# A change to a kernel

A Trainium2 kernel in Tile for eight cores. Each change is traced through the code before it is run; then its result is given, and at the end why.

## The inputs

From the reference program:

~~~python
kernel_name = 'mk_audio_tower_d1_tok_audfeat1024_r4_69e794'
~~~

The reference program's inputs, by name, type and shape, before any split over the cores:

~~~text
x: bfloat16 [32, 750, 256]
L0_tok_h0: bfloat16 [8]
L0_attn_Wk: bfloat16 [256, 256]
L0_attn_Wr: bfloat16 [256, 256]
L0_attn_Wo: bfloat16 [256, 256]
L0_attn_time_decay: bfloat16 [256]
L0_attn_time_first: bfloat16 [256]
L0_ffn_router_w: bfloat16 [256, 8]
L0_ffn_router_b: bfloat16 [8]
L0_ffn_W1: bfloat16 [8, 256, 1024]
L0_ffn_b1: bfloat16 [8, 1024]
L0_ffn_W2: bfloat16 [8, 1024, 256]
L0_ffn_b2: bfloat16 [8, 256]
~~~

## The kernel

This version passes the check below.

~~~python
import contextlib
from concourse import mybir
import concourse.bass as bass
from concourse.replica_groups import get_cc_xor_peer_info
F32 = mybir.dt.float32
BF = mybir.dt.bfloat16
I32 = mybir.dt.int32
U32 = mybir.dt.uint32
AF = mybir.ActivationFunctionType
OP = mybir.AluOpType
AX = mybir.AxisListType
NEG = -1e38
EPS = 1e-5
NOV = 5
KB = 2
NG = 4
NA = 3
NST = 2
P = 128
ZROW = P * (8 + NOV)
TW = 37
WW = 128 + TW + 128
def input_shard_spec():
    return {"x": (("core_a", "core_b", "hbm"), None, None)}
def kernel(tc, ins, outs):
    nc = tc.nc
    x, out = ins["x"], outs[0]
    V, S, G, T = nc.vector, nc.scalar, nc.gpsimd, nc.tensor
    stt = V.scalar_tensor_tensor
    with contextlib.ExitStack() as es:
        cst = es.enter_context(tc.sbuf_pool(name="cst", bufs=1))
        wk = es.enter_context(tc.sbuf_pool(name="wk", bufs=2))
        ps = es.enter_context(tc.psum_pool(name="ps", bufs=1))
        dr = es.enter_context(tc.tile_pool(name="dr", bufs=1, space=bass.MemoryType.DRAM))
        def psum(tag, shape, dt=F32, bufs=2):
            return ps.tile(shape, dt, tag=tag, name=tag, bufs=bufs)
        def sb(name, shape, dt=F32):
            return cst.tile(shape, dt, name=name)
        def tmp(name, shape, dt=F32, bufs=2):
            return wk.tile(shape, dt, tag=name, name=name, bufs=bufs)
        S.add_instruction(mybir.InstLoadActFuncSet(name=nc.get_next_instruction_name(), act_func_set_id=6))
        h0b = sb("h0b", [P, 8], BF)
        nc.sync.dma_start(out=h0b[:], in_=ins["L0_tok_h0"][None, :].to_broadcast([P, 8]))
        xs = sb("xs", [P, 4, 6, 256], BF)
        def load_x(eng, b):
            eng.dma_start(out=xs[:, b, 0:5, :], in_=x[b, 0:640, :].rearrange("(k p) c -> p k c", p=P))
            eng.dma_start(out=xs[0:110, b, 5, :], in_=x[b, 640:750, :])
        load_x(nc.scalar, 0)
        load_x(nc.sync, 1)
        wnat = sb("wnat", [P, 3, 2, 256], BF)
        for i, n in enumerate(["L0_attn_Wk", "L0_attn_Wr", "L0_attn_Wo"]):
            (nc.scalar if i == 0 else nc.sync).dma_start(out=wnat[:, i], in_=ins[n][:, :].rearrange("(k p) c -> p k c", p=P))
        tdn = sb("tdn", [4, P], BF)
        for i, n in enumerate(["L0_attn_time_decay", "L0_attn_time_first"]):
            nc.scalar.dma_start(out=tdn[2 * i:2 * i + 2, :], in_=ins[n].rearrange("(k p) -> k p", p=P))
        load_x(nc.sync, 2)
        load_x(nc.sync, 3)
        rw = sb("rw", [P, 2, 8], BF)
        nc.sync.dma_start(out=rw[:], in_=ins["L0_ffn_router_w"][:, :].rearrange("(k p) e -> p k e", p=P))
        rb = sb("rb", [P, 8], BF)
        nc.sync.dma_start(out=rb[:], in_=ins["L0_ffn_router_b"][None, :].to_broadcast([P, 8]))
        b1n = sb("b1n", [64, P], BF)
        nc.sync.dma_start(out=b1n[:], in_=ins["L0_ffn_b1"][:, :].rearrange("e (k p) -> (e k) p", p=P))
        b2 = sb("b2", [8, 256], BF)
        nc.sync.dma_start(out=b2[:], in_=ins["L0_ffn_b2"][:, :])
        w1 = sb("w1", [P, 8, 2, 1024], BF)
        w2 = sb("w2", [P, 8, 8, 256], BF)
        for e in range(8):
            nc.sync.dma_start(out=w2[:, e], in_=ins["L0_ffn_W2"][e].rearrange("(k p) d -> p k d", p=P))
        for e in range(8):
            nc.sync.dma_start(out=w1[:, e], in_=ins["L0_ffn_W1"][e].rearrange("(k p) f -> p k f", p=P))
        every1 = sb("every", [P, 8, 3, 256], BF)
        V.memset(every1[:, 0:4], 0.0)
        zero = sb("zero", [P, 512], BF)
        V.memset(zero[:], 0.0)
        acc_ps = [[psum("h", [P, 2, 256], bufs=4) for _ in range(2)] for _ in range(2)]
        for _ in range(3):
            for t in acc_ps[0] + acc_ps[1]:
                T.matmul(t[:], lhsT=zero[:, 0:P], rhs=zero[:], start=True, stop=True, skip_group_check=True)
        eq = sb("eq", [P, TW, 22], BF)
        G.memset(eq[:], 1.0)
        G.affine_select(out=eq[:], in_=eq[:], compare_op=OP.is_equal, fill=0.0, base=18,
                        pattern=[[-4, TW], [-1, 22]], channel_multiplier=1)
        ident = sb("ident", [P, P], BF)
        G.memset(ident[:], 1.0)
        G.affine_select(out=ident[:], in_=ident[:], compare_op=OP.is_equal, fill=0.0, base=0,
                        pattern=[[-1, P]], channel_multiplier=1)
        hpad = sb("hpad", [P, 36])
        V.memset(hpad[:], 0.0)
        wide = sb("wide", [P, 3, WW], BF)
        G.memset(wide[:, :, 0:128], 0.0)
        G.memset(wide[:, :, 128 + 29:WW], 0.0)
        V.tensor_copy(hpad[:, 14:22], h0b[:])
        prod = sb("prod", [P, 22, 8])
        hrev = sb("hrev", [P, 8])
        V.tensor_copy(hrev[:], h0b[:, ::-1])
        hsh = bass.AP(tensor=hpad[:].tensor, offset=hpad[:].offset, ap=[list(hpad[:].ap[0]), [1, 22], [2, 8]])
        V.tensor_tensor(out=prod[:], in0=hsh, in1=hrev[:, None, :].to_broadcast([P, 22, 8]), op=OP.mult)
        gt_ = sb("gt_", [P, 7, 22], BF)
        with nc.allow_low_precision("conv taps go to bf16"):
            def taps(k, a, b):
                V.tensor_reduce(out=gt_[:, k], in_=prod[:, :, a:b], axis=AX.X, op=OP.add)
            taps(0, 0, 8)
            tp = sb("tp", [P, TW, 22], BF)
            V.tensor_tensor(out=tp[:], in0=eq[:], in1=gt_[:, 0:1, :].to_broadcast([P, TW, 22]), op=OP.mult)
            V.tensor_reduce(out=wide[:, 1, 128:128 + TW], in_=tp[:], axis=AX.X, op=OP.add)
            V.tensor_copy(wide[:, 0, 131:128 + TW], wide[:, 1, 131:128 + TW])
            V.tensor_copy(wide[:, 2, 128:128 + 29], wide[:, 1, 128:128 + 29])
            for k, col, w_, rng in ((0, 0, 0, ((0, 2), (0, 4), (0, 6))), (1, 29, 2, ((2, 8), (4, 8), (6, 8)))):
                for m, (a, b) in enumerate(rng):
                    taps(1 + 3 * k + m, a, b)
                tq = sb(f"tq{k}", [P, 3, 22], BF)
                V.tensor_tensor(out=tq[:], in0=eq[:, col:col + 3, :], in1=gt_[:, 1 + 3 * k:4 + 3 * k], op=OP.mult)
                V.tensor_reduce(out=wide[:, w_, 128 + col:131 + col], in_=tq[:], axis=AX.X, op=OP.add)
        wT = sb("wT", [P, 4, 2, 256], BF)
        for i in range(3):
            pt = psum("H", [P, 2, 2, P], BF)
            for a in range(2):
                for b in range(2):
                    T.transpose(pt[:, b, a], wnat[:, i, a, b * P:(b + 1) * P], ident[:])
            S.copy(wT[:, i].rearrange("p b (a q) -> p b a q", a=2), pt[:])
            if i == 0:
                V.tensor_scalar(out=wT[:, 3].rearrange("p b (a q) -> p b a q", a=2), in0=pt[:], scalar1=-1.0, scalar2=None, op0=OP.mult)
        pt = psum("mm", [P, 4], BF, 1)
        T.transpose(pt[:], tdn[:], ident[0:4, 0:4])
        tdu = sb("tdu", [P, 4])
        S.copy(tdu[:], pt[:])
        w = sb("w", [P, 2])
        uw = sb("uw", [P, 2])
        S.activation(w[:], tdu[:, 0:2], AF.Exp)
        V.tensor_scalar(out=w[:], in0=w[:], scalar1=-1.0, scalar2=None, op0=OP.mult)
        V.tensor_add(uw[:], w[:], tdu[:, 2:4])
        w3 = sb("w3", [P, 3, 2], BF)
        wrest = sb("wrest", [P, 2])
        V.tensor_copy(w3[:, 0], w[:])
        V.tensor_sub(wrest[:], w[:], w3[:, 0])
        V.tensor_copy(w3[:, 1], wrest[:])
        V.tensor_sub(wrest[:], wrest[:], w3[:, 1])
        V.tensor_copy(w3[:, 2], wrest[:])
        wrow = sb("wrow", [3, 2, P], BF)
        pt = psum("mm", [3, 2, P], BF, 1)
        for ht in range(2):
            T.transpose(pt[:, ht], w3[:, :, ht], ident[:])
        S.copy(wrow[:], pt[:])
        ones3 = sb("ones3", [3, 2, 191], BF)
        G.memset(ones3[:], 1.0)
        nuw = sb("nuw", [P, 2])
        V.tensor_scalar(out=nuw[:], in0=uw[:], scalar1=-1.0, scalar2=None, op0=OP.mult)
        zf = sb("zf", [P, 1])
        V.memset(zf[:], 0.0)
        epst = sb("epst", [P, 1])
        V.memset(epst[:], EPS)
        axs, bxs = [], []
        for hf in range(2):
            for lst, nm, v, dt in ((axs, "ax", 0.0, BF), (bxs, "bx", 0.0, BF)):
                t = sb(f"{nm}{hf}", [P, 2, 2, 194], dt)
                G.memset(t[:, :, :, 0:1], v)
                lst.append(t)
        iota1 = sb("iota1", [P, P], BF)
        G.iota(iota1[:], pattern=[[1, P]], base=1, channel_multiplier=0, allow_small_or_imprecise_dtypes=True)
        iota8 = sb("iota8", [P, 8])
        G.iota(iota8[:], pattern=[[1, 8]], base=0, channel_multiplier=0, allow_small_or_imprecise_dtypes=True)
        rowb = sb("rowb", [P, 8])
        G.iota(rowb[:, 0:NA], pattern=[[P, NA]], base=-1, channel_multiplier=0, allow_small_or_imprecise_dtypes=True)
        G.iota(rowb[:, NA:8], pattern=[[P, 8 - NA]], base=(NA + NOV) * P - 1, channel_multiplier=0, allow_small_or_imprecise_dtypes=True)
        ones = sb("ones", [P, P], BF)
        G.memset(ones[:], 1.0)
        tri = sb("tri", [P, P], BF)
        G.affine_select(out=tri[:], in_=ones[:], compare_op=OP.is_gt, fill=0.0, base=0,
                        pattern=[[1, P]], channel_multiplier=-1)
        jcol = sb("jcol", [P, NOV, 8])
        G.iota(jcol[:], pattern=[[1, NOV], [0, 8]], base=0, channel_multiplier=0, allow_small_or_imprecise_dtypes=True)
        b1f = sb("b1f", [P, 8, 8])
        nb1 = sb("nb1", [P, 8, 8])
        b1m = sb("b1m", [P, 8, 4, 8], BF)
        b2c = sb("b2c", [8, 256], BF)
        G.memset(b1m[:], 0.0)
        pt = psum("mm", [P, 64], BF, 1)
        T.transpose(pt[:], b1n[:], ident[0:64, 0:64])
        S.copy(b1f[:].rearrange("p e k -> p (e k)"), pt[:])
        G.tensor_scalar(out=nb1[:], in0=b1f[:], scalar1=-1.0, scalar2=None, op0=OP.mult)
        for e in range(8):
            G.tensor_copy(b1m[:, e, :, e], b1f[:, e, 0:4])
        def bias_setup():
            pc = psum("H", [8, 256])
            for e in range(8):
                for f in range(4):
                    T.matmul(pc[:], lhsT=b1m[:, e, f, :], rhs=w2[:, e, f, :], start=e == 0 and f == 0, stop=e == 7 and f == 3)
            V.tensor_add(b2c[:], pc[:], b2[:])
        WIN = [
            [(0, kb, 0) for kb in (1, 2, 3, 0)],
            [(0, 3, 128), (0, 4, 128), (1, 1, -64), (1, 0, -64), (0, 5, 128)],
            [(1, kb, 64) for kb in range(1, 6)],
        ]
        def mma(dst, lhsT, rhs):
            T.matmul(dst, lhsT=lhsT, rhs=rhs, start=False, stop=True, skip_group_check=True)
        def conv(hf, dst, i):
            for b, kb, t0 in WIN[i]:
                K = 110 if kb == 5 else P
                off = 128 + t0 - 32 * kb
                mma(dst, wide[0:K, 0 if kb == 0 else (2 if kb == 5 else 1), off:off + 128], xs[0:K, 2 * hf + b, kb, :])
        last = {}
        def layernorm(hp):
            st = tmp("st", [P, 3, 6])
            mv = tmp("mv", [P, 3, 2])
            for i in range(3):
                V.bn_stats(out=st[:, i], in_=hp[i])
                V.bn_aggr(out=mv[:, i], in_=st[:, i])
            rs = tmp("rs", [P, 3])
            S.activation(rs[:], mv[:, :, 1], AF.Ln, bias=epst[:])
            S.activation(rs[:], rs[:], AF.Exp, scale=-0.5)
            nm = tmp("nm", [P, 3])
            stt(out=nm[:], in0=mv[:, :, 0], scalar=-1.0, in1=rs[:], op0=OP.mult, op1=OP.mult)
            xn = [tmp(f"xn{i}", [P, 256], BF) for i in range(3)]
            for i in range(3):
                if i == 2:
                    V.tensor_scalar(out=xn[i][:], in0=hp[i], scalar1=rs[:, i:i + 1], scalar2=nm[:, i:i + 1], op0=OP.mult, op1=OP.add)
                else:
                    last["act"] = S.activation(xn[i][:], hp[i], AF.Identity, bias=nm[:, i:i + 1], scale=rs[:, i:i + 1])
            return xn
        def transp(xn, tag, bank="mm"):
            xT = tmp(tag, [P, 2, 384], BF)
            for c in range(2):
                pt = psum(bank, [P, 3, P], BF, 1)
                for i in range(3):
                    T.transpose(pt[:, i], xn[i][:, c * P:(c + 1) * P], ident[:])
                if c:
                    S.copy(xT[:, c], pt[:])
                else:
                    V.tensor_copy(xT[:, c], pt[:])
            return xT
        yd = [dr.tile([ZROW + 1, 256], BF, name=f"yd{hf}") for hf in range(2)]
        xd = [nc.dram_tensor(f"xd{hf}", [ZROW, 256], BF) for hf in range(2)]
        for t in xd:
            nc.sync.dma_start(out=t[NA * P:ZROW, :].rearrange("(n p) c -> p n c", p=P), in_=zero[:, None, 0:256].to_broadcast([P, 8 + NOV - NA, 256]))
        G.dma_start(out=yd[1][ZROW:ZROW + 1, :], in_=zero[0:1, 0:256])
        nc.sync.dma_start(out=yd[0][(NA + NST) * P:(NA + NOV) * P, :].rearrange("(n p) c -> p n c", p=P), in_=zero[:, None, 0:256].to_broadcast([P, NOV - NST, 256]))
        mine = [[sb(f"mine{hf}{i}", [P, 256], BF) for i in range(3)] for hf in range(2)]
        every = [xs[:].rearrange("p b (a i) c -> p (b a) i c", a=2), every1[:]]
        state = [None, None]
        def front(hf):
            acc = acc_ps[hf]
            hp = [acc[0][:, 0], acc[0][:, 1], acc[1][:, 0]]
            for i in range(3):
                conv(hf, hp[i], i)
            xn = layernorm(hp)
            xT = transp(xn, f"xT{hf}", "m" if hf else "mm")
            def t4(nm, dt=BF):
                return tmp(f"{nm}{hf}", [P, 2, 2, 192], dt, 1)
            v, er, e2, s1, s2, ev, n1, dn = (t4(n) for n in ("v", "er", "e2", "s1", "s2", "ev", "n1", "dn"))
            nd, m1 = (t4(n, F32) for n in ("nd", "m1"))
            m2, sa, sc = (tmp(n, [P, 2, 2, 192], F32, 1) for n in ("m2", "sa", "sc"))
            er1 = er
            xb = xT[:].rearrange("p c (b t) -> p c b t", b=2)
            def proj(j, ht, tag, bufs):
                pt = psum(tag, [P, 2, 192], bufs=bufs)
                for c in range(2):
                    T.matmul(pt[:], lhsT=wT[:, j, c, ht * P:(ht + 1) * P], rhs=xT[:, c, :], start=c == 0, stop=c == 1)
                return pt
            G.memset(nd[:, :, :, 0:1], NEG)
            for ht in range(2):
                pt = psum("H" if hf == 0 else "m", [P, 2, 191], bufs=2 if hf == 0 else 1)
                col = slice(ht * P, (ht + 1) * P)
                for c in range(2):
                    T.matmul(pt[:], lhsT=wT[:, 0, c, col], rhs=xb[:, c, :, 0:191], start=c == 0, stop=False)
                    T.matmul(pt[:], lhsT=wT[:, 3, c, col], rhs=xb[:, c, :, 1:192], start=False, stop=False)
                T.matmul(pt[:], lhsT=wrow[:, ht], rhs=ones3[:], start=False, stop=True)
                for b in range(2):
                    V.tensor_tensor_scan(out=nd[:, ht, b, 1:192], data0=zf[:].to_broadcast([P, 191]), data1=pt[:, b],
                                         initial=0.0, op0=OP.max, op1=OP.add)
            for ht in range(2):
                pt = proj(1, ht, "m" if hf or ht == 0 else "mm", 1)
                S.copy(v[:, ht], pt[:])
                S.activation(er[:, ht], pt[:], AF.Exp, scale=-1.0)
                G.tensor_scalar(out=er1[:, ht], in0=er[:, ht], scalar1=1.0, scalar2=None, op0=OP.add)
            state[hf] = dict(hp=hp, acc=acc)
            def wkv():
                wkv_body(hf, v, er, e2, s1, s2, ev, n1, dn, nd, m1, m2, sa, sc)
            state[hf]["wkv"] = wkv
        def wkv_body(hf, v, er, e2, s1, s2, ev, n1, dn, nd, m1, m2, sa, sc):
            ax, bx = axs[hf], bxs[hf]
            e1, n2, o, er1 = m1, er, s2, er
            D = er
            for ht in range(2):
                if hf == 0:
                    V.tensor_scalar(out=m1[:, ht], in0=nd[:, ht], scalar1=0.0, scalar2=-1.0, op0=OP.min, op1=OP.mult)
                else:
                    S.activation(m1[:, ht], nd[:, ht], AF.Relu, scale=-1.0)
                (G if hf or ht else V).tensor_scalar(out=m2[:, ht], in0=nd[:, ht], scalar1=0.0, scalar2=None, op0=OP.max)
                S.activation(e1[:, ht], m1[:, ht], AF.Exp, scale=-1.0)
                S.activation(e2[:, ht], m2[:, ht], AF.Exp, scale=-1.0)
                S.activation(sc[:, ht], nd[:, ht], AF.Relu, bias=nuw[:, ht:ht + 1])
                S.activation(sa[:, ht], nd[:, ht], AF.Relu, bias=uw[:, ht:ht + 1], scale=-1.0)
                S.activation(s2[:, ht], sc[:, ht], AF.Exp, scale=-1.0)
                S.activation(s1[:, ht], sa[:, ht], AF.Exp, scale=-1.0)
            for ht in range(2):
                (G if hf or ht else V).tensor_tensor(out=ev[:, ht], in0=e2[:, ht], in1=v[:, ht], op=OP.mult)
                G.tensor_tensor(out=n1[:, ht], in0=s2[:, ht], in1=v[:, ht], op=OP.mult)
                for b in range(2):
                    V.tensor_tensor_scan(out=bx[:, ht, b, 1:193], data0=e1[:, ht, b], data1=e2[:, ht, b],
                                         initial=0.0, op0=OP.mult, op1=OP.add)
                V.tensor_tensor(out=dn[:, ht], in0=s1[:, ht], in1=bx[:, ht, :, 0:192], op=OP.mult)
                V.tensor_tensor(out=dn[:, ht], in0=dn[:, ht], in1=s2[:, ht], op=OP.add)
                V.tensor_tensor(out=D[:, ht], in0=er1[:, ht], in1=dn[:, ht], op=OP.mult)
                S.activation(sa[:, ht], D[:, ht], AF.Ln)
                S.activation(dn[:, ht], sa[:, ht], AF.Exp, scale=-1.0)
                for b in range(2):
                    V.tensor_tensor_scan(out=ax[:, ht, b, 1:193], data0=e1[:, ht, b], data1=ev[:, ht, b],
                                         initial=0.0, op0=OP.mult, op1=OP.add)
                V.tensor_tensor(out=n2[:, ht], in0=s1[:, ht], in1=ax[:, ht, :, 0:192], op=OP.mult)
                V.tensor_tensor(out=n1[:, ht], in0=n1[:, ht], in1=n2[:, ht], op=OP.add)
                V.tensor_tensor(out=o[:, ht], in0=n1[:, ht], in1=dn[:, ht], op=OP.mult)
            state[hf]["of"] = o[:].rearrange("p a b t -> p a (b t)")
        def route(hf):
            hp, acc, of = (state[hf][k] for k in ("hp", "acc", "of"))
            spare = acc[1][:, 1]
            for i in range(3):
                for ht in range(2):
                    mma(hp[i], of[:, ht, i * P:(i + 1) * P], wT[:, 2, ht, :])
            xn2 = layernorm(hp)
            x2T = transp(xn2, f"xT{hf}")
            lg = tmp("lg", [P, 3, 8])
            mx = tmp("mx", [P, 3, 8])
            ix = tmp("ix", [P, 3, 8], U32)
            ptl = spare[:, 0:24].rearrange("p (i e) -> p i e", e=8)
            for i in range(3):
                for c in range(2):
                    mma(ptl[:, i], x2T[:, c, i * P:(i + 1) * P], rw[:, c, :])
            V.tensor_add(lg[:], ptl, rb[:, None, :].to_broadcast([P, 3, 8]))
            for i in range(3):
                V.max(out=mx[:, i], in_=lg[:, i])
                V.max_index(out=ix[:, i], in_max=mx[:, i], in_values=lg[:, i])
            gt = tmp("gt", [P, 2, 3])
            V.tensor_sub(gt[:, 1], mx[:, :, 1], mx[:, :, 0])
            S.activation(gt[:, 1], gt[:, 1], AF.Exp)
            ixf = tmp("ixf", [P, 3, 2])
            V.tensor_copy(ixf[:], ix[:, :, 0:2])
            M12 = tmp("M12", [P, 2, 3, 8])
            for k in range(2):
                V.tensor_tensor(out=M12[:, k], in0=iota8[:, None, :].to_broadcast([P, 3, 8]),
                                in1=ixf[:, :, k:k + 1].to_broadcast([P, 3, 8]), op=OP.is_equal)
            M = tmp("M", [P, 3, 8], BF)
            V.tensor_add(M[:], M12[:, 0], M12[:, 1])
            ppos = spare[:, 32:64].rearrange("p (i e) -> p i e", e=8)
            for i in range(3):
                for j in range(i + 1):
                    mma(ppos[:, i], tri[:] if j == i else ones[:], M[:, j])
            for j in range(3):
                mma(ppos[:, 3], ones[:], M[:, j])
            pos1 = tmp("pos1", [P, 4, 8])
            last[f"pos{hf}"] = stt(out=pos1[:, 0:3], in0=ppos[:, 0:3], scalar=1.0, in1=M[:], op0=OP.add, op1=OP.mult)
            V.tensor_copy(pos1[:, 3], ppos[:, 3])
            V.tensor_scalar(out=gt[:, 0], in0=gt[:, 1], scalar1=1.0, scalar2=None, op0=OP.add)
            V.reciprocal(gt[:, 0], gt[:, 0])
            V.tensor_mul(gt[:, 1], gt[:, 1], gt[:, 0])
            comb = tmp("comb", [P, 3, 8])
            t2 = tmp("t2", [P, 3, 8])
            for k, dst in ((0, comb), (1, t2)):
                G.tensor_tensor(out=dst[:], in0=M12[:, k], in1=gt[:, k, :, None].to_broadcast([P, 3, 8]), op=OP.mult)
            G.tensor_tensor(out=comb[:], in0=comb[:], in1=t2[:], op=OP.add)
            combb = tmp("combb", [P, 3, 8], BF)
            G.tensor_copy(combb[:], comb[:])
            ov = tmp("ov", [P, 8])
            V.tensor_scalar(out=ov[:], in0=pos1[:, 3], scalar1=256.0, scalar2=None, op0=OP.is_gt)
            stt(out=ov[:], in0=pos1[:, 3], scalar=128.0, in1=ov[:], op0=OP.is_gt, op1=OP.add)
            inc = tmp("inc", [P, 8])
            V.tensor_tensor_scan(out=inc[:], data0=ov[:], data1=ov[:], initial=0.0, op0=OP.add, op1=OP.bypass)
            exs = tmp("exs", [P, 8])
            V.tensor_sub(exs[:], inc[:], ov[:])
            V.tensor_scalar(out=exs[:], in0=exs[:], scalar1=128.0, scalar2=-128.0, op0=OP.mult, op1=OP.add)
            po = tmp("po", [P, 3, 8])
            V.tensor_add(po[:], pos1[:, 0:3], exs[:, None, :].to_broadcast([P, 3, 8]))
            stt(out=po[:], in0=pos1[:, 0:3], scalar=128.0, in1=po[:], op0=OP.is_gt, op1=OP.mult)
            sl = tmp("sl", [P, 2, 3])
            for k in range(2):
                V.tensor_mul(t2[:], po[:], M12[:, k])
                V.tensor_reduce(out=sl[:, k], in_=t2[:], axis=AX.X, op=OP.add)
            ecmp = tmp("ecmp", [P, NOV, 8])
            V.tensor_tensor(out=ecmp[:], in0=inc[:, None, :].to_broadcast([P, NOV, 8]), in1=jcol[:], op=OP.is_le)
            ej = tmp("ej", [P, NOV + 1])
            V.tensor_reduce(out=ej[:, 0:NOV], in_=ecmp[:], axis=AX.X, op=OP.add)
            V.tensor_scalar(out=ej[:, 0:NOV], in0=ej[:, 0:NOV], scalar1=7.0, scalar2=None, op0=OP.min)
            V.tensor_copy(ej[:, NOV:], inc[:, 7:8])
            eji = tmp("eji", [P, NOV + 1], I32)
            V.tensor_copy(eji[:], ej[:])
            over = tmp("over", [P, 3, 8])
            row = tmp("row", [P, 3, 8])
            idx = tmp("idx", [P, 2, 3], I32)
            idf = tmp("idf", [P, 2, 3])
            ex2 = tmp("ex2", [P, 8])
            stt(out=ex2[:], in0=exs[:], scalar=NA * 128.0 - 1, in1=rowb[:], op0=OP.add, op1=OP.subtract)
            stt(out=over[:], in0=pos1[:, 0:3], scalar=128.0, in1=ex2[:, None, :].to_broadcast([P, 3, 8]), op0=OP.is_gt, op1=OP.mult)
            V.tensor_add(over[:], over[:], pos1[:, 0:3])
            V.tensor_add(row[:], over[:], rowb[:, None, :].to_broadcast([P, 3, 8]))
            t3 = tmp("t3", [P, 2, 3, 8])
            def pick(dst):
                V.tensor_tensor(out=t3[:], in0=M12[:], in1=row[:, None].to_broadcast([P, 2, 3, 8]), op=OP.mult)
                V.tensor_reduce(out=idf[:], in_=t3[:], axis=AX.X, op=OP.add)
                V.tensor_copy(dst[:], idf[:])
            pick(idx)
            fidx = idx
            sent = []
            for i in range(3):
                for k in range(2):
                    sent.append(G.indirect_dma_start(out=xd[hf][:, :], out_offset=bass.IndirectOffsetOnAxis(ap=idx[:, k, i:i + 1], axis=0),
                                         in_=xn2[i][:], in_offset=None, bounds_check=ZROW - 1, oob_is_err=False))
            for a in range(6):
                for b in range(a):
                    tc.declare_no_dep(sent[a].ins, sent[b].ins, reason="no two choices share a row")
            if hf == 1:
                fidx = tmp("fidx", [P, 2, 3], I32)
                V.tensor_scalar(out=over[:], in0=row[:], scalar1=float((NA + NST) * P), scalar2=None, op0=OP.is_lt)
                stt(out=row[:], in0=row[:], scalar=-float(ZROW), in1=over[:], op0=OP.add, op1=OP.mult)
                V.tensor_scalar(out=row[:], in0=row[:], scalar1=float(ZROW), scalar2=None, op0=OP.add)
                pick(fidx)
            xdl = tmp("xdl", [P, 8 - NA + NOV, 256], BF)
            for q, m in ((0, NST), (NOV, 3), (NOV + 3, 5 - NA), (NST, NOV - NST)):
                nc.sync.dma_start(out=xdl[:, q:q + m], in_=xd[hf][(NA + q) * P:(NA + q + m) * P, :].rearrange("(e p) c -> p e c", p=P))
            last["pool"] = sent[-1]
            state[hf] = dict(xdl=xdl, acc=hp, xn2=xn2, pos1=pos1, comb=comb, combb=combb, sl=sl, ej=ej, eji=eji, M12=M12, gt=gt, idx=fidx)
        def spread(src):
            px = psum("mm", [P, 2, P], BF, bufs=1)
            for c in range(2):
                T.transpose(px[:, c], src[:, c * P:(c + 1) * P], ident[:])
            xg = tmp("xg", [P, 2, P], BF, 3)
            S.copy(xg[:], px[:])
            return xg
        def gather(hf, st, Pm):
            px = psum("mm", [P, 2, P], bufs=1)
            for c in range(2):
                for i in range(3):
                    T.matmul(px[:, c], lhsT=st["xn2"][i][:, c * P:(c + 1) * P], rhs=Pm[:, i], start=i == 0, stop=i == 2)
            xg = tmp("xg", [P, 2, P], BF, 3)
            S.copy(xg[:], px[:])
            return xg
        def layer1(xg, W1, bias, nbias):
            hT = tmp("hT", [P, 8, P], BF, 3)
            for q in range(2):
                pt = psum("H", [P, 4, P])
                for f in range(4):
                    for c in range(2):
                        T.matmul(pt[:, f], lhsT=W1(c, q * 4 + f), rhs=xg[:, c], start=c == 0, stop=c == 1)
                if q == 0:
                    last["dve"] = V.tensor_tensor(out=hT[:, 0:4], in0=pt[:], in1=nbias[:, 0:4, None].to_broadcast([P, 4, P]), op=OP.max)
                else:
                    for f in range(4):
                        S.activation(hT[:, 4 + f], pt[:, f], AF.Relu, bias=bias[:, 4 + f:5 + f])
            return hT
        def layer2(hf, st, Pm, hT, W2, row):
            py = psum("m", [P, 256], bufs=1)
            for f in range(8):
                last["pe"] = T.matmul(py[:], lhsT=hT[:, f], rhs=W2(f), start=f == 0, stop=f == 7)
            y = tmp("ysb", [P, 256], BF, 3)
            if row is not None:
                (V.tensor_copy if hf else S.copy)(y[:], py[:])
                last["y"] = nc.sync.dma_start(out=yd[hf][row:row + P, :], in_=y[:])
                return
            pg = psum("mm", [P, 3, P], BF, 1)
            for i in range(3):
                T.transpose(pg[:, i], Pm[:, i], ident[:])
            gT = tmp("gT", [P, 3, P], BF)
            S.copy(gT[:], pg[:])
            V.tensor_copy(y[:], py[:])
            for i in range(3):
                mma(st["acc"][i], gT[:, i], y[:])
        def fetch(hf, st):
            yg = wnat if hf == 0 else tmp("nd0", [P, 3, 2, 256], BF, 1)
            for i in range(3):
                for k in range(2):
                    last["pool"] = G.indirect_dma_start(out=yg[:, i, k], out_offset=None, in_=yd[hf][:, :],
                                         in_offset=bass.IndirectOffsetOnAxis(ap=st["idx"][:, k, i:i + 1], axis=0))
            st["yg"] = yg
        def gate_diagonals(hf):
            st = state[hf]
            st["dg"] = tmp(f"m1{hf}", [P, 2, 3, P], BF, 1)
            with tc.issue_after(last["pool"].ins):
                for k in range(2):
                    for i in range(3):
                        G.tensor_scalar(out=st["dg"][:, k, i], in0=ident[:], scalar1=st["gt"][:, k, i:i + 1], scalar2=None, op0=OP.mult)
        def add_fetched(st):
            for i in range(3):
                for k in range(2):
                    mma(st["acc"][i], st["dg"][:, k, i], st["yg"][:, i, k])
        def rare(hf, nov, j=NST):
            with tc.If(nov > j, preferred_fallthrough_block=False):
                rare_tile(hf, j)
                if j == NST:
                    rare(hf, nov, j + 1)
                elif j + 1 < NOV:
                    rare_tile(hf, j + 1)
        def rare_tile(hf, j):
            st = state[hf]
            px = psum("mm", [P, 2, P], BF, 1)
            for c in range(2):
                T.transpose(px[:, c], st["xdl"][:, j, c * P:(c + 1) * P], ident[:])
            xg = tmp("rxg", [P, 2, P], BF, 1)
            V.tensor_copy(xg[:], px[:])
            Pm, bj = overflow_onehot(st, j), overflow_bias(st, j, True)
            ev_ = T.value_load(st["eji"][0:1, j:j + 1], min_val=0, max_val=7)
            hT = tmp("rhT", [P, 8, P], BF, 1)
            for q in range(2):
                pt = psum("mm", [P, 4, P], F32, 1)
                for f in range(4):
                    for c in range(2):
                        T.matmul(pt[:, f], lhsT=w1[:, bass.ds(ev_, 1), c, (q * 4 + f) * P:(q * 4 + f + 1) * P].rearrange("p a f -> p (a f)"),
                                 rhs=xg[:, c], start=c == 0, stop=c == 1)
                if q == 0:
                    V.tensor_tensor(out=hT[:, 0:4], in0=pt[:], in1=bj[:, 1, 0:4, None].to_broadcast([P, 4, P]), op=OP.max)
                else:
                    for f in range(4):
                        V.tensor_scalar(out=hT[:, 4 + f], in0=pt[:, f], scalar1=bj[:, 0, 4 + f:5 + f], scalar2=0.0, op0=OP.add, op1=OP.max)
            py = psum("mm", [P, 256], F32, 1)
            for f in range(8):
                T.matmul(py[:], lhsT=hT[:, f], rhs=w2[:, bass.ds(ev_, 1), f, :].rearrange("p a f -> p (a f)"), start=f == 0, stop=f == 7)
            y = tmp("rysb", [P, 256], BF, 1)
            V.tensor_copy(y[:], py[:])
            pg = psum("mm", [P, 3, P], BF, 1)
            for i in range(3):
                T.transpose(pg[:, i], Pm[:, i], ident[:])
            gT = tmp("rgT", [P, 3, P], BF, 1)
            V.tensor_copy(gT[:], pg[:])
            for i in range(3):
                mma(st["acc"][i], gT[:, i], y[:])
        def overflow_onehot(st, j):
            Pm = tmp("rPm", [P, 3, P], BF, 1)
            sj = tmp("rsj", [P, 2, 3], F32, 1)
            V.tensor_scalar(out=sj[:], in0=st["sl"][:], scalar1=-128.0 * j, scalar2=None, op0=OP.add)
            for i in range(3):
                tb = tmp("rtb", [P, 2, P], BF, 1)
                for k in range(2):
                    V.tensor_scalar(out=tb[:, k], in0=iota1[:], scalar1=sj[:, k, i:i + 1], scalar2=st["gt"][:, k, i:i + 1],
                                    op0=OP.is_equal, op1=OP.mult)
                V.tensor_tensor(out=Pm[:, i], in0=tb[:, 0], in1=tb[:, 1], op=OP.add)
            return Pm
        def overflow_bias(st, j, rare=False):
            pre, bufs, eng = ("r", 1, V) if rare else ("", 2, G)
            oh = tmp(pre + "oh", [P, 8], F32, bufs)
            eng.tensor_scalar(out=oh[:], in0=iota8[:], scalar1=st["ej"][:, j:j + 1], scalar2=None, op0=OP.is_equal)
            bt = tmp(pre + "bt", [P, 8, 8], F32, bufs)
            eng.tensor_tensor(out=bt[:], in0=b1f[:].rearrange("p e f -> p f e"), in1=oh[:, None, :].to_broadcast([P, 8, 8]), op=OP.mult)
            bj = tmp(pre + "bj", [P, 2, 8], F32, bufs)
            V.tensor_reduce(out=bj[:, 0], in_=bt[:], axis=AX.X, op=OP.add)
            V.tensor_scalar(out=bj[:, 1], in0=bj[:, 0], scalar1=-1.0, scalar2=None, op0=OP.mult)
            return bj
        def moe(hf):
            st = state[hf]
            acc, pos1, comb, combb, eji = (st[k] for k in ("acc", "pos1", "comb", "combb", "eji"))
            nd_ = 8 if hf == 0 else NA
            lead = NA if hf else NG
            def onehot(e, gated):
                Pm = tmp("Pm", [P, 3, P], BF, 3)
                for i in range(3):
                    gate = dict(scalar2=comb[:, i, e:e + 1], op1=OP.mult) if gated else dict(scalar2=None)
                    V.tensor_scalar(out=Pm[:, i], in0=iota1[:], scalar1=pos1[:, i, e:e + 1], op0=OP.is_equal, **gate)
                return Pm
            def dynw(j):
                ev_ = T.value_load(eji[0:1, j:j + 1], min_val=0, max_val=7)
                return (lambda c, f: w1[:, bass.ds(ev_, 1), c, f * P:(f + 1) * P].rearrange("p a f -> p (a f)"),
                        lambda f: w2[:, bass.ds(ev_, 1), f, :].rearrange("p a f -> p (a f)"))
            def static(e):
                src = st["xdl"][:, NOV + e - NA] if e >= (NA if hf else NG) else None
                row = (e if e < NA else NOV + e) * P
                return lambda: (src, onehot(e, src is not None) if src is None or e >= nd_ else None, lambda c, f: w1[:, e, c, f * P:(f + 1) * P],
                                lambda f: w2[:, e, f, :], b1f[:, e], nb1[:, e], row if e < nd_ else None)
            def dynamic(j):
                def make():
                    bj = overflow_bias(st, j)
                    d1, d2 = dynw(j)
                    return st["xdl"][:, j], None, d1, d2, bj[:, 0], bj[:, 1], (NA + j) * P
                return make
            def pipeline(makers, after=()):
                n = len(makers)
                ts, xg, hT = [None] * n, [None] * n, [None] * n
                def start(e):
                    ts[e] = makers[e]()
                    xg[e] = gather(hf, st, ts[e][1]) if ts[e][0] is None else spread(ts[e][0])
                for e in range(min(2, n)):
                    start(e)
                for e in range(n + 1):
                    if e < n:
                        hT[e] = layer1(xg[e], ts[e][2], ts[e][4], ts[e][5])
                        if e + 2 < n:
                            start(e + 2)
                    if e:
                        layer2(hf, st, ts[e - 1][1], hT[e - 1], ts[e - 1][3], ts[e - 1][6])
                        if e in after:
                            after[e]()
                    yield
            def bias_out():
                ptc = psum("mm", [8, 3, P], BF, 1)
                for i in range(3):
                    T.transpose(ptc[:, i], combb[:, i], ident[:])
                ct = tmp("ct", [8, 3, P], BF)
                S.copy(ct[:], ptc[:])
                for i in range(3):
                    mma(acc[i], ct[:, i], b2c[:])
            after = {3: bias_out}
            if hf == 0:
                after[9] = lambda: gate_diagonals(0)
            if hf == 1:
                def fetch_early():
                    fetch(0, state[0])
                def fetch_late():
                    fetch(1, st)
                after[1] = fetch_early
                def finish_early():
                    with tc.issue_after(last["pe"].ins):
                        add_fetched(state[0])
                    finish(0)
                def add_late():
                    with tc.issue_after(last["pe"].ins):
                        add_fetched(st)
                after[4] = finish_early
                after[NA + NST] = fetch_late
                after[2] = lambda: gate_diagonals(1)
                after[9] = add_late
            yield from pipeline([static(e) for e in range(lead)] + [dynamic(j) for j in range(NST)] + [static(e) for e in range(lead, 8)], after)
            if hf == 1:
                finish(1)
        def finish(hf):
            st = state[hf]
            for i in range(3):
                (V.tensor_copy if i == 2 else S.copy)(mine[hf][i][:], st["acc"][i])
        slots = [every[hf].rearrange("p r i c -> p r (i c)") for hf in range(2)]
        def exchange(cc, hf, receive=True):
            for arm in tc.SwitchCoreId([mybir.EngineType.Pool], n=256):
                rank = arm.logical % 8
                if rank and (hf or not receive):
                    to = get_cc_xor_peer_info(arm.logical, rank, node_id_4=arm.node_id_4)
                    for i in range(3):
                        cc.remote_dma(every[hf][:, rank, i, :], mine[hf][i][:], remote_sem=cc.sems[(1 + i) * hf], pid=to.peer_pid,
                                      routing_id=to.peer_routing_id, dma_engine_mask=to.peer_dma_mask)
                elif not rank:
                    if hf == 0 and not receive:
                        cc.wait_entry_barrier(synchronizes=slots)
                    if receive:
                        n = sum(get_cc_xor_peer_info(arm.logical + r, r, node_id_4=arm.node_id_4).peer_dma_mask.bit_count()
                                for r in range(1, 8))
                        if hf == 0:
                            cc.wait_inc(cc.sems[0], 3 * n, acquire=[slots[0]])
                        else:
                            for i in range(3):
                                cc.wait_inc(cc.sems[1 + i], n, acquire=[every[1][:, :, i, :]])
            if receive:
                dst = out[:, :, :].rearrange("b t c -> (b t) c").rearrange("(r h i p) c -> h p r i c", h=2, p=P, i=3)[hf]
                with tc.issue_after(last["y"].ins):
                    for i in range(3):
                        nc.scalar.dma_start(out=dst[:, 0, i, :], in_=mine[hf][i][:])
                    for i in range(3):
                        (nc.scalar if i == 1 and hf else nc.sync).dma_start(out=dst[:, 1:, i, :], in_=every[hf][:, 1:, i, :])
        front(0)
        state[0]["wkv"]()
        front(1)
        G.memset(xs[96:P, :, 5, :], 0.0)
        G.memset(every1[:, 4:8], 0.0)
        with tc.high_priority(400):
            route(0)
        bias_setup()
        for t, _ in enumerate(moe(0)):
            if t == KB:
                state[1]["wkv"]()
                route(1)
        with tc.collective(replica_groups=[list(range(8))], shared_outs=slots, sems=4) as cc:
            for t, _ in enumerate(moe(1)):
                if t in (0, 3):
                    rare(t // 3, nc.values_load(state[t // 3]["eji"][0:1, NOV:NOV + 1], engines=[mybir.EngineType.PE, mybir.EngineType.DVE], min_val=0, max_val=NOV))
                if t == 5:
                    exchange(cc, 0, False)
                if t == 8:
                    exchange(cc, 0)
            exchange(cc, 1)
~~~

## The check

Each version is built for the chip and then run in the instruction-level simulator with its race detector on. The run must end, and the outputs must be finite and agree with the reference within bounds. A version can fail by a data race, a semaphore race, a deadlock, NaN or inf, wrong values, a read of memory that it has not written, or a refusal by the build. The simulator fills memory that was never written with NaN and refuses most reads of bytes that still belong to an earlier tile. Tile gives a tile its slot at its first write; tiles of one tag take their slots in the order in which the code first writes them, while other ready work may be reordered; a deadlock over slots is found when the kernel is built. The race detector takes semaphore waits and drains, with what follows from them, as order. Queue order serves between TensorE's matmuls and transposes, except in the row-tile case below; on another engine it does not order a compute instruction's write after an earlier compute instruction's read, whatever the distance. It also counts as data races, when nothing orders them, two engines on one PSUM bank and 32-partition quadrant, reads included; two matmuls from different row tiles of one tiling mode into one bank and quadrant; and two Pool instructions in which different Q7 cores both read or both write the same 16 partitions, the cores being counted from each operand's start partition. A wait on an engine's compute instruction covers its earlier compute instructions. Most reads of SBUF or PSUM bytes last written under another tensor's name are refused, padding included.

## Change 1, to the kernel above

~~~diff
--- before.py
+++ after.py
@@ -481,10 +481,10 @@
             for i in range(3):
                 for k in range(2):
                     mma(st["acc"][i], st["dg"][:, k, i], st["yg"][:, i, k])
-        def rare(hf, nov, j=NST):
+        def rare(hf, nov, j=0):
             with tc.If(nov > j, preferred_fallthrough_block=False):
                 rare_tile(hf, j)
-                if j == NST:
+                if j == 0:
                     rare(hf, nov, j + 1)
                 elif j + 1 < NOV:
                     rare_tile(hf, j + 1)
@@ -596,7 +596,7 @@
                     mma(acc[i], ct[:, i], b2c[:])
             after = {3: bias_out}
             if hf == 0:
-                after[9] = lambda: gate_diagonals(0)
+                after[8] = lambda: gate_diagonals(0)
             if hf == 1:
                 def fetch_early():
                     fetch(0, state[0])
@@ -611,10 +611,10 @@
                     with tc.issue_after(last["pe"].ins):
                         add_fetched(st)
                 after[4] = finish_early
-                after[NA + NST] = fetch_late
+                after[NA] = fetch_late
                 after[2] = lambda: gate_diagonals(1)
-                after[9] = add_late
-            yield from pipeline([static(e) for e in range(lead)] + [dynamic(j) for j in range(NST)] + [static(e) for e in range(lead, 8)], after)
+                after[8] = add_late
+            yield from pipeline([static(e) for e in range(lead)] + [dynamic(j) for j in range(0)] + [static(e) for e in range(lead, 8)], after)
             if hf == 1:
                 finish(1)
         def finish(hf):
~~~

### Trace

1. The diff, in order.
   - `rare` starts at `j=0` in place of `NST`, and its test becomes `j == 0`. This touches the r* tags, PSUM "mm" and `st["acc"]`.
   - `after[9]` becomes `after[8]` for `gate_diagonals(0)` (tag m10).
   - `after[NA + NST]` becomes `after[NA]` for `fetch_late` (`yd[1]`, tag nd0).
   - `after[9]` becomes `after[8]` for `add_late`.
   - The maker list uses `range(0)`, so no `dynamic(j)` tile runs in either half.

2. Rare recursion. `rare(hf, nov, 0)` opens If nov>0 and runs tile 0. It then calls j=1, which opens If nov>1, runs tile 1, and by `elif j + 1 < NOV` runs tile 2. Tiles 3 and 4 are never emitted, whereas the old nest ran 2, then 3 and 4. A half with nov of 4 or 5 therefore loses tiles. That needs an extreme spread of 768 choices, so it is a side fault.

3. Pipeline length. The list has 8 makers: half 0 has lead 4 plus 4 statics, and half 1 has 3 plus 5. `for e in range(n + 1)` yields at t=0..8. `if t == 8: exchange(cc, 0)` is still reached, and keys 8 fire at e=8 before that yield. `t == KB` (2) and `t in (0, 3)` are reached too. `finish(1)` follows the last yield and precedes `exchange(cc, 1)`. Nothing is skipped here.

4. Does each `after` key stay distinct? `after = {3: bias_out}` is built first and NA = 3. For hf=1 the keys become 3, 1, 4, 3 again, 2 and 8. `after[NA] = fetch_late` overwrites `bias_out`. The old key was 5, so both used to run. In half 1 the three `mma(acc[i], ct[:, i], b2c[:])` are now absent. `b2c` holds `b2` plus the correction for `max(pt, -b1)` in blocks 0..3, so half 1 lacks that whole term. It is finite and certain, and its size depends on the drawn biases.

5. Who writes the overflow rows of `yd`? Layer 2 with a row stores `yd[hf][row:row + P, :]`. Static rows for hf=0 are e·128 for e<3 and (5+e)·128 for e=3..7. Rows 384..639 came only from `dynamic(0)` and `dynamic(1)` with `(NA + j) * P`. The zero fill of `yd[0]` covers `(NA + NST) * P:(NA + NOV) * P`, rows 640..1023. After the change nothing writes rows 384..639.

6. Are those rows read? For hf=0 `fidx = idx`, unchanged. An overflow choice in tile 0 has its `row` moved to 384 and up, and `fetch` gathers that row into `yg`. For hf=1 the diversion tests `row < float((NA + NST) * P)`, that is below 640, so rows 384..639 stay undiverted and go to `yd[1]`, also unwritten. `rare_tile` adds its result straight into `st["acc"]` and never stores to `yd`, so it does not fill the gap.

7. Consequence. Never-written DRAM holds NaN in the simulator. `add_fetched` multiplies `yg` by the gate diagonals in `mma(st["acc"][i], ...)`. A NaN row of the moving operand meets every output partition, zero weights included, so one overflow token spreads NaN over its 128-token block of accumulators.

8. Does overflow happen? It needs one expert above 128 of 384 tokens in any half. The mean is 96, there are 128 expert-half pairs over eight cores, and neighbouring tokens are correlated by the convolution and the scan. The passing code ran two overflow tiles unconditionally and called only the third onward `rare`. The inputs are not printed, so this is likely rather than certain.

9. Fetch order. At e=3 in half 1, `layer2` for tile 2 has just been issued, so rows 0..383 of `yd[1]` have their stores before `fetch_late` in program order. Experts from 3 up have row None and accumulate directly; their choices divert to `ZROW`, which is zero-filled. Without overflow this fetch is sound.

10. Tags and slots. `oh`, `bt` and `bj` simply lose their non-rare users. The `dg` tiles reuse m10 and m11 as before (1536 bytes inside 3072). The PSUM "mm" order follows code order with the rare tiles inside their If. `rare(0)` at t=0 precedes `finish_early` at e=4, and `rare(1)` at t=3 precedes `finish(1)`. No cycle appears.

11. Weighing. The overwritten `bias_out` makes half 1 wrong by the bias term on any input with nonzero biases. Any overflow brings NaN earlier, since `add_fetched(state[0])` at e=4 precedes every output comparison. Since overflow is expected somewhere in sixteen halves, the forecast is NaN on the way, with wrong values next.

Verdict before the run: it produces NaN or inf (chance of passing: 6 in 100).

### Result

The version produced NaN or inf.

~~~text
concourse.bass_interp.WorkerFailure: Worker process crashed during simulation: 1 (exit code 1), 2 (exit code 1), 3 (exit code 1), 4 (exit code 1), 5 (exit code 1), 6 (exit code 1), 7 (exit code 1), 8 (exit code 1)
Worker 1 raised bass_rust.NonfiniteError: yd0_292 has 3328 nan elements, 10.15625% of the runs that the gather moves
(The other workers' errors are in this exception's `raised`, and on stderr.)
~~~

## Trying a fix

Steps 5 and 6 found it: rows 384..639 of `yd[0]`. Worker 1's 3328 NaN elements are 13 rows of 256; 10.15625% of 128 × 256. Zero fill and diversion must start at `NA * P`. Steps 4 and 2 name the lost `bias_out` and tiles 3, 4; both return.

~~~diff
--- before.py
+++ after.py
@@ -235,5 +235,5 @@
             nc.sync.dma_start(out=t[NA * P:ZROW, :].rearrange("(n p) c -> p n c", p=P), in_=zero[:, None, 0:256].to_broadcast([P, 8 + NOV - NA, 256]))
         G.dma_start(out=yd[1][ZROW:ZROW + 1, :], in_=zero[0:1, 0:256])
-        nc.sync.dma_start(out=yd[0][(NA + NST) * P:(NA + NOV) * P, :].rearrange("(n p) c -> p n c", p=P), in_=zero[:, None, 0:256].to_broadcast([P, NOV - NST, 256]))
+        nc.sync.dma_start(out=yd[0][NA * P:(NA + NOV) * P, :].rearrange("(n p) c -> p n c", p=P), in_=zero[:, None, 0:256].to_broadcast([P, NOV, 256]))
         mine = [[sb(f"mine{hf}{i}", [P, 256], BF) for i in range(3)] for hf in range(2)]
         every = [xs[:].rearrange("p b (a i) c -> p (b a) i c", a=2), every1[:]]
@@ -410,5 +410,5 @@
             if hf == 1:
                 fidx = tmp("fidx", [P, 2, 3], I32)
-                V.tensor_scalar(out=over[:], in0=row[:], scalar1=float((NA + NST) * P), scalar2=None, op0=OP.is_lt)
+                V.tensor_scalar(out=over[:], in0=row[:], scalar1=float(NA * P), scalar2=None, op0=OP.is_lt)
                 stt(out=row[:], in0=row[:], scalar=-float(ZROW), in1=over[:], op0=OP.add, op1=OP.mult)
                 V.tensor_scalar(out=row[:], in0=row[:], scalar1=float(ZROW), scalar2=None, op0=OP.add)
@@ -487,6 +487,7 @@
                 if j == 0:
                     rare(hf, nov, j + 1)
-                elif j + 1 < NOV:
-                    rare_tile(hf, j + 1)
+                else:
+                    for k in range(j + 1, NOV):
+                        rare_tile(hf, k)
         def rare_tile(hf, j):
             st = state[hf]
@@ -602,4 +603,5 @@
                     fetch(0, state[0])
                 def fetch_late():
+                    bias_out()
                     fetch(1, st)
                 after[1] = fetch_early
~~~

Half 0 gathers zeros for overflow rows, half 1 diverts them to `ZROW`, and `rare_tile` adds their result once. Half 1 gets its bias term back at key 3. The nest keeps two levels and covers all five tiles; a surplus tile has an all-zero `Pm` and zero-filled `xd` rows. The main risk is the conditional path, which now executes for common inputs and may reveal a race or slot fault that was hidden. Chance of passing: 82 in 100.

The patched version passed the check.

The run confirms that no gather meets NaN now and that bounds hold with key 3 serving both calls; the patched version was not run on a chip. The patch cures the fault and keeps the dynamic tiles out of `pipeline`. It gives up a finer skip: with `nov` at 2, tiles 2 to 4 run too, where change 1 ran only tile 2. No run tested the nest or `bias_out()` hunk alone.

## Why change 1 failed

The rule: every DRAM row that an index can name needs a store or a fill before the gather, even where the value is to count as zero. It comes from the check's text: memory that was never written holds NaN.

Before the change `dynamic(0)` and `dynamic(1)` stored rows 384..639, exactly the overflow rows that the zero fill of `yd[0]` left out; after it nothing wrote them, and the indices still named them.

On a chip harm is shown by the code: the unwritten rows would hold whatever DRAM held, and `add_fetched` multiplies them by the gates into the accumulators that become the output. A chip was not run.

The trace in hindsight. Steps 5 and 6 decided it and hold.

Step 11 places the NaN at "`add_fetched(state[0])` at e=4"; the message stops at the gather itself, issued by `after[1]` at e=1, so step 7's spread through the matmul was never reached.

Step 2's "needs an extreme spread" is overstated: four tiles need only four experts at 129, 516 of the 768 choices.

Step 8 rested on a guess about the inputs; the result settles it, overflow does occur.

Step 4's overwritten `bias_out` is by the code a real second fault, which the message does not reach. The patched version calls it at the head of `fetch_late`, and its nest runs tiles 3 and 4 again. No run showed either fault by itself.

To carry over. When a change removes the tile that stores a range of DRAM rows, recompute which rows every remaining gather's indices can name, and find a store or fill for each. When a callback key is renumbered, check that it does not replace another entry of the same dictionary.
